# A change to a kernel

A Trainium2 kernel in raw Bass. Each change is traced through the code before it is run; then its result is given, and at the end why.

## The inputs

From the reference program:

~~~python
kernel_name = 'mk_cond_resid_d2_seqx_r2_108ed7'
~~~

The reference program's inputs, by name, type and shape:

~~~text
x: float32 [8, 512, 2048]
itok_B_4_50: int32 [8]
condB_scale: float32 [8]
itok_Bx4096x4096_0_255: int32 [8, 2048, 2048]
condB_wscale: float32 [8]
itok_Bx4096_0_255: int32 [8, 2048]
condB_bscale: float32 [8]
_lenS: int32 [8]
L0_cond_A: float32 [64, 2048, 16]
L0_cond_B: float32 [64, 16, 2048]
L1_cond_weight: float32 [2048, 2048]
L1_cond_bias: float32 [2048]
~~~

## The kernel

This version passes the check below. Parts that the changes do not touch are left out, as marked.

~~~python
def build_program(nc, x, ids, scale, wq, wscale, bq, bscale, zp, lora_a, lora_b, weight, bias, out):
    import concourse.bass as bass
    from concourse import mybir
    from contextlib import ExitStack
    F32, F32R, F16 = mybir.dt.float32, mybir.dt.float32r, mybir.dt.float16
    BF16, I32 = mybir.dt.bfloat16, mybir.dt.int32
    ALU, ACT, AX = mybir.AluOpType, mybir.ActivationFunctionType, mybir.AxisListType
    P = 128
    BATCHES, SEQ, D = x.shape
    OUTS = weight.shape[0]
    ADAPTERS = wq.shape[0]
    RANK = lora_a.shape[2]
    KB = D // P
    BLOCKS = BATCHES * SEQ // P
    PER_BATCH = SEQ // P
    HALF = OUTS // 2
    TILE = 512
    ROWS = HALF // P
    PIECE = 1024
    PIECES = D // PIECE * ADAPTERS
    WQ_SLOTS = 4
    GROUP = 4
    GROUPS = KB // GROUP
    TR_BANKS, ACC_BANKS = 4, 2
    GP = 256
    FIRST = 8
    STEPS = HALF // GP
    STACK = 4 * RANK + 2
# ... lines 29 to 31 left out
    x_v = x.rearrange("b (t p) i -> (b t) p i", p=P)
# ... lines 33 to 36 left out
    g_dram = nc.dram_tensor("g_stack", (BATCHES, 4 * RANK, OUTS), F32).ap()
    gb_dram = nc.dram_tensor("bias_stack", (2, OUTS), F32).ap()
    bt_dram = nc.dram_tensor("b_parts", (BATCHES + 1, P, KB * 2 * RANK), F16).ap()
    a_dram = nc.dram_tensor("a_parts", (P, 2 * KB * P), F16).ap()
    ctx = ExitStack()
    with ctx:
        def sb(name, shape, dt):
            return ctx.enter_context(nc.sbuf_tensor(name, shape, dt))
        def sem(name):
            return ctx.enter_context(nc.semaphore(name))
        vt0 = sb("vt0", [P, 2, KB, HALF], F16)
        half1 = sb("half1", [P, 2 * KB * HALF], F16)
        vt1 = half1[:].rearrange("p (s k o) -> p s k o", s=2, k=KB)
        vt = [vt0, vt1]
        space = half1[:].bitcast(F32)
        a_nat = space[:, 0:D].rearrange("p (k c) -> p k c", k=KB)
# ... lines 53 to 64 stand in the diff
        v_nat = sb("v_nat", [P, D], F32)
        junk = sb("junk", [P, PIECE], BF16)
        g_f = sb("g_f", [P, GP], F32)
        g_hi = sb("g_hi", [P, GP], F32R)
        g_lo = sb("g_lo", [P, GP], F32R)
        g_st = sb("g_st", [STACK, OUTS], F32R)
        v_inv = sb("v_inv", [P, OUTS], BF16)
        out_sb = sb("out_sb", [P, 2, TILE], F32)
        bt = sb("bt", [P, KB, 2 * RANK], F16)
# ... lines 74 to 76 left out
        t_lo = sb("t_lo", [P, RANK], F32)
        t_f = sb("t_f", [P, RANK], F32)
        t_st = sb("t_st", [P, STACK], F32R)
        t_t = sb("t_t", [STACK, FIRST, P], F32R)
# ... lines 81 to 91 left out
        b_col = sb("b_col", [P, OUTS // P], F32)
# ... lines 93 to 95 left out
        x_sc = sb("x_sc", [P, FIRST, 2], F32)
# ... lines 97 to 100 left out
        acc = [ctx.enter_context(nc.psum_tensor(f"acc{i}", [P, TILE], F32)) for i in range(ACC_BANKS)]
        tr = [ctx.enter_context(nc.psum_tensor(f"tr{i}", [P, TILE], F32)) for i in range(TR_BANKS)]
        g_ps = ctx.enter_context(nc.psum_tensor("g_ps", [P, TILE], F32))
        misc = ctx.enter_context(nc.psum_tensor("misc", [P, TILE], F32))
        t_ps = misc[:, 0:2 * RANK]
        tt_ps = misc[0:STACK, 32:160]
        asum_ps = misc[:, 416:417]
        inv_ps, brow_ps = g_ps[:, 0:128], g_ps[0:2, 128:256]
        bq_ps, bias_ps, abc_ps = g_ps[:, 0:128], g_ps[:, 128:144], g_ps[:, 256:384]
        ids_in, small_in, a_in, b_in, x_in, w_in = map(sem, ("ids_in", "small_in", "a_in", "b_in", "x_in", "w_in"))
        wq_in = [sem(f"wq_in{s}") for s in range(WQ_SLOTS)]
        ident_ok, coef_ok, bq_ok, bqt_ok = map(sem, ("ident_ok", "coef_ok", "bq_ok", "bqt_ok"))
        b_abs, b_scale, b_scaled = map(sem, ("b_abs", "b_scale", "b_scaled"))
        a_absd, a_sum, a_diag, a_bc, a_scaled, a_hi, a_lo = map(
            sem, ("a_absd", "a_sum", "a_diag", "a_bc", "a_scaled", "a_hi", "a_lo"))
        bt_out, bt_in, a_out, a_back = map(sem, ("bt_out", "bt_in", "a_out", "a_back"))
        wq_used, v_sum, v_abs, v_scale, v_scaled, v_diag, v_bc, v_row, gb_out = map(
            sem, ("wq_used", "v_sum", "v_abs", "v_scale", "v_scaled", "v_diag", "v_bc", "v_row", "gb_out"))
        x_abs, x_scale, x_scaled = map(sem, ("x_abs", "x_scale", "x_scaled"))
        tr_done, hi_done, tr_free = map(sem, ("tr_done", "hi_done", "tr_free"))
        t_done, t_split, tt_done, tt_ok = map(sem, ("t_done", "t_split", "tt_done", "tt_ok"))
        g_done, g_free, g_ok, g_out, gs_in = map(sem, ("g_done", "g_free", "g_ok", "g_out", "gs_in"))
        tile_done, acc_free = map(sem, ("tile_done", "acc_free"))
# ... lines 124 to 146 stand in the diff
        class Phase:
            def __init__(self, first, batches, chunks, before, rows):
                self.first, self.batches, self.chunks, self.rows = first, batches, chunks, rows
                self.c = len(chunks)
                if self.c == 2:
                    self.at = {(0, 12): "x", (1, 2): "x", (1, 6): "x", (1, 10): "x"}
                else:
# ... lines 154 to 167 stand in the diff
                order = sorted(at.items())
                seen = {"x": 0, "v": 0}
                for n, ((c, k), kind) in enumerate(order):
                    if c == ci:
# ... lines 172 to 184 stand in the diff
            return bank[:].rearrange("p (m c) -> p m c", m=GROUP)
        def store_g(eng, piece):
            eng.wait_ge(g_ok, piece + 1)
            for dup in range(2):
                for part, src in enumerate((g_hi, g_lo)):
                    r0 = (2 * part + dup) * RANK
                    eng.dma_start(g_dram[:, r0:r0 + RANK, piece * GP:(piece + 1) * GP],
                                  src[:].bitcast(F32)).then_inc(g_out, 16)
        def first_tile(n):
# ... lines 194 to 203 stand in the diff
                    if not (isinstance(r, int) and r * PIECES + n < WQ_SLOTS):
                        sp.wait_ge(wq_used, r * PIECES + n - WQ_SLOTS + 1)
# ... lines 206 to 212 stand in the diff
                n = sp.value_load(ids_sb[0:1, b:b + 1], min_val=0, max_val=lora_a.shape[0] - 1)
                sp.dma_start(b_nat[b * RANK:(b + 1) * RANK, :],
# ... lines 215 to 227 stand in the diff
            for piece in range(STEPS, 2 * STEPS):
                store_g(sp, piece)
            sp.wait_ge(g_out, 16 * 4 * OUTS // GP)
        @block.gpsimd
        def _(pool):
# ... lines 233 to 238 left out
            def load_bt(b):
                pool.dma_start(bt_flat, bt_dram[bass.ds(b, 1)].rearrange("b p c -> (b p) c")).then_inc(bt_in, 16)
# ... lines 241 to 243 left out
            load_bt(1)
            def load_first_stacks(step):
                cols = slice(step * GP, (step + 1) * GP)
                pool.wait_ge(g_out, 16 * 4 * (step + 1))
                pool.wait_ge(gb_out, 16 * 2 * (step + 1))
                for b in range(FB):
                    to = slice(b * HALF + step * GP, b * HALF + (step + 1) * GP)
                    pool.dma_start(g_st[0:4 * RANK, to].bitcast(F32), g_dram[b, :, cols]).then_inc(gs_in, 16)
                    pool.dma_start(g_st[4 * RANK:STACK, to].bitcast(F32), gb_dram[:, cols]).then_inc(gs_in, 16)
            load_first_stacks(0)
            for n in range(STEPS * FIRST):
                step, q = first_tile(n)
                if n == PER_BATCH:
                    pool.wait_ge(t_done, 2 * PER_BATCH)
                    load_bt(2)
                if q == FIRST - 2 and step < STEPS - 1:
                    load_first_stacks(step + 1)
                pool.wait_ge(acc_free, n + ACC_BANKS + 1)
# ... lines 262 to 277 stand in the diff
                            pool.wait_ge(acc_free, n + t + ACC_BANKS + 1)
                            pool.dma_start(
                                out_v[bass.ds(b * PER_BATCH + j, 1), :, c * TILE:(c + 1) * TILE].rearrange(
                                    "t p o -> (t p) o"), out_sb[:, t % 2, :]).then_inc(out_free[t % 2], 16)
                            if j == PER_BATCH - 1 and ci == 0:
                                pool.wait_ge(t_done, ph.q0 + it * PER_BATCH + PER_BATCH)
                                load_bt(b + 1)
            phase(p2)
            phase(p3)
            phase(p4)
            last = p4.after()[1]
            for s in range(2):
                pool.wait_ge(out_free[s], 16 * (last // 2))
# ... lines 291 to 298 stand in the diff
                        act.drain()
                    s = act.activation(junk[:], src[:, h * PIECE:(h + 1) * PIECE], ACT.Abs,
                                       bias=c0[:] if done is v_abs else 0.0,
                                       accum_out=sums[:, col + h:col + h + 1])
                s.then_inc(done, 1)
# ... lines 304 to 313 stand in the diff
            def v_hi(half, r, m, g, bank):
                o = (r - half * ROWS) * P
                hi(g, bank, vt[half][:, 0, m * GROUP:(m + 1) * GROUP, bass.ds(o, P)])
            def v_rows(r, first=False):
                act.wait_ge(v_bc, r + 1)
                act.activation(v_inv[:, bass.ds(r * P, P)], inv_ps, ACT.Copy)
                if not first:
                    act.wait_ge(gb_out, 16 * r)
# ... lines 322 to 333 stand in the diff
                act.wait_ge(tt_done, q + 1)
                act.activation(t_t[:, slot, :], tt_ps, ACT.Copy).then_inc(tt_ok, 1)
            for i, src in enumerate((scale, wscale, bscale)):
                act.dma_start(small[:, i, :], src.rearrange("(o a) -> o a", o=1).to_broadcast([P, ADAPTERS])
                              ).then_inc(small_in, 16)
            act.dma_start(zp_i[:], zp.rearrange("(o a) -> o a", o=1).to_broadcast([P, ADAPTERS])).then_inc(small_in, 16)
# ... lines 340 to 350 stand in the diff
                        act.wait_ge(tr_done, g + m + 1)
                        act.activation(
# ... lines 353 to 385 stand in the diff
            act.wait_ge(a_out, 16)
            def batch(ph, it, loads):
                q0, g0 = ph.q0 + it * PER_BATCH, ph.g0 + it * ph.groups
                for j in range(PER_BATCH):
# ... lines 390 to 398 stand in the diff
                                if m == GROUPS - 1:
# ... lines 400 to 407 stand in the diff
                batch(p2, it, lambda q: q)
            for it in range(p3.batches):
                batch(p3, it, lambda q: q % BLOCKS)
            with act.Fori(0, p4.batches) as it:
                batch(p4, it, lambda q: q - BLOCKS)
            act.wait_ge(x_in, 16 * (p4.after()[0] + 2))
        @block.vector
        def _(dve):
            def pow2(total, s, inv):
                ti, bi = total.bitcast(I32), bits[:].bitcast(I32)
                dve.drain()
                dve.tensor_scalar(bi, ti, EXP_MASK, None, ALU.bitwise_and)
                dve.drain()
# ... lines 421 to 425 left out
            def lo(g, bank, dst, part_hi):
                dve.wait_ge(hi_done, g + 1)
                dve.tensor_tensor(dst, group_view(tr[bank]), part_hi, ALU.subtract).then_inc(tr_free, 1)
            def x_pow2(q, slot):
                dve.wait_ge(x_abs, q + 1)
                dve.tensor_tensor(tot[:], sums[:, 0:1], sums[:, 1:2], ALU.add)
                pow2(tot[:], x_sc[:, slot, 0:1], x_sc[:, slot, 1:2]).then_inc(x_scale, 1)
            def x_lo(dst, m, g, bank):
                ks = slice(m * GROUP, (m + 1) * GROUP)
                lo(g, bank, dst[:, 1, ks, :], dst[:, 0, ks, :])
            def v_terms(r, pieces, v=v_nat[:]):
                for n in pieces:
                    a, h = n // 2, n % 2
                    if n == 0:
                        dve.wait_ge(w_in, 16 * (r + 1))
                    dve.wait_ge(wq_in[n % WQ_SLOTS], 16 * (r * (PIECES // WQ_SLOTS) + n // WQ_SLOTS + 1))
                    if n >= 2:
                        dve.wait_ge(wq_used, r * PIECES + n - 1)
# ... lines 444 to 446 left out
                if n == PIECES - 1:
                    dve.wait_ge(wq_used, (r + 1) * PIECES)
                    own = v[:, bass.ds(r * P, P)]
                    dve.tensor_tensor(own, own, ident[:], ALU.add).then_inc(v_sum, 1)
            def v_pow2(r):
                dve.wait_ge(v_abs, r + 1)
                dve.tensor_tensor(tot[:], sums[:, 2:3], sums[:, 3:4], ALU.add)
                pow2(tot[:], v_sc[:, 0:1], v_sc[:, 1:2])
                dve.drain()
                dve.tensor_scalar(v_sc[:, 2:3], c0[:], v_sc[:, 0:1], None, ALU.mult).then_inc(v_scale, 1)
                dve.tensor_scalar(diag[:], ident[:], v_sc[:, 1:2], None, ALU.mult)
                dve.tensor_scalar(b_tmp[:], b_col[:, bass.ds(r, 1)], v_sc[:, 0:1], None, ALU.mult)
                dve.drain()
                dve.tensor_copy(b_pair[:, 0:1], b_tmp[:])
                dve.drain()
                dve.tensor_tensor(b_pair[:, 1:2], b_tmp[:], b_pair[:, 0:1].bitcast(F32),
                                  ALU.subtract).then_inc(v_diag, 1)
            def v_lo(half, r, m, g, bank):
# ... lines 465 to 467 left out
            def t_parts(q, slot):
# ... lines 469 to 480 left out
            def evacuate(n, pair, parity, slot, cols):
                dve.wait_ge(tile_done, n + 2)
                if not (isinstance(pair, int) and pair == 0):
                    dve.wait_ge(out_free[parity], 16 * pair)
# ... lines 485 to 488 left out
            def g_parts(pieces):
                for n in pieces:
                    at, done = (0, n + 1) if n < STEPS else (n % 2 * GP, STEPS + (n - STEPS) // 2 + 1)
                    dve.wait_ge(g_done, done)
                    if n:
                        dve.wait_ge(g_out, 16 * 4 * n)
                    dve.tensor_scalar(g_f[:], g_ps[:, at:at + GP], a_sc[:, 1:2], b_sc[:, 1:2],
                                      ALU.mult, ALU.mult).then_inc(g_free, 1)
# ... lines 497 to 499 left out
                    dve.tensor_tensor(g_lo[:], g_f[:], g_hi[:].bitcast(F32), ALU.subtract).then_inc(g_ok, 1)
            dve.memset(tot[:], 0.0).then_inc(tr_free, TR_BANKS)
            dve.memset(bits[:], 0.0).then_inc(acc_free, ACC_BANKS)
            dve.wait_ge(small_in, 16 * 6)
# ... lines 504 to 513 left out
            dve.tensor_scalar(b_col[:], bias_ps, c0[:], None, ALU.add)
            for a in range(ADAPTERS):
                dve.drain()
                dve.scalar_tensor_tensor(b_col[:], bq_ps[:, a * KB:(a + 1) * KB], coef[:, 1, a:a + 1], b_col[:],
# ... lines 518 to 528 stand in the diff
                        dve.tensor_tensor(bt_all[:, :, ks, 0:RANK].rearrange("p b k r -> p k b r"),
# ... lines 530 to 561 stand in the diff
                    evacuate(i, i // 2, i % 2, q, slice(step * GP, (step + 1) * GP))
            def tile_out(ph, it, t, c, slot):
                evacuate(ph.n0 + it * ph.tiles + t, ph.n0 // 2 + it * (ph.tiles // 2) + t // 2, t % 2,
                         slot, slice(c * TILE, (c + 1) * TILE))
            def batch(ph, it):
                q0, g0 = ph.q0 + it * PER_BATCH, ph.g0 + it * ph.groups
                for j in range(PER_BATCH):
                    for ci, c in enumerate(ph.chunks):
                        t = j * ph.c + ci
                        if t:
                            tile_out(ph, it, t - 1, ph.chunks[(ci - 1) % ph.c], (j - (ci == 0)) % 2)
                        if ci == 0:
                            t_parts(q0 + j, j % 2)
                            x_pow2(q0 + j + 1, (j + 1) % 2)
                        r = ROWS + it * 2 + j // 2
                        if ph.rows:
# ... lines 578 to 590 stand in the diff
            g_parts(range(STEPS, 2 * STEPS))
            with dve.Fori(0, p3.batches) as it:
                batch(p3, it)
            with dve.Fori(0, p4.batches) as it:
                batch(p4, it)
        @block.tensor
        def _(pe):
            def group(g, bank, src, m):
                pe.wait_ge(tr_free, g + 1)
                for i in range(GROUP):
                    k = m * GROUP + i
                    last = pe.transpose(tr[bank][:, i * P:(i + 1) * P], src[:, k * P:(k + 1) * P], ident[:])
                last.then_inc(tr_done, 1)
            def v_spread(r, pieces):
                if pieces:
                    pe.wait_ge(g_free, pieces)
# ... lines 607 to 609 left out
            def g_product(a_parts, v, size, done, rows, groups):
                pe.wait_ge(v_row, rows)
                pe.wait_ge(tr_free, TR_BANKS + groups)
                if done:
                    pe.wait_ge(g_free, done)
                for k in range(KB):
                    for s, (pa, pv) in enumerate(((0, 0), (0, 1), (1, 0))):
                        last = pe.matmul(g_ps[:, 0:size], a_parts[:, pa, k, :], v[:, pv, k, :],
                                         start=(k == 0 and s == 0), stop=(k == KB - 1 and s == 2))
                last.then_inc(g_done, 1)
            def t_product(q, x_t, groups):
                pe.wait_ge(tr_free, TR_BANKS + groups)
                if not (isinstance(q, int) and q == 0):
                    pe.wait_ge(tt_ok, q)
                for k in range(KB):
                    pe.matmul(t_ps, x_t[:, 0, k, :], bt[:, k, :], start=(k == 0), stop=False)
                    last = pe.matmul(t_ps[:, RANK:], x_t[:, 1, k, :], bt[:, k, RANK:],
                                     start=False, stop=(k == KB - 1))
                last.then_inc(t_done, 1)
            def tt_turn(q):
                pe.wait_ge(t_split, q + 1)
                pe.transpose(tt_ps, t_st[:].bitcast(F32), ident[:]).then_inc(tt_done, 1)
            pe.wait_ge(ident_ok, 2)
            pe.wait_ge(bq_ok, 1)
            pe.transpose(bq_ps, bq_f[:], ident[:])
# ... lines 635 to 664 stand in the diff
                        pe.wait_ge(a_lo, 1)
                    g_product(a_first, vt0[:, :, :, i * GP:(i + 1) * GP], GP, i, 2 * i + 2,
                              first_group["v_turn", 2 * i + 1] + GROUPS)
                elif kind == "tile":
                    step, q = first_tile(i)
                    bank = acc[i % ACC_BANKS][:, 0:GP]
                    pe.wait_ge(acc_free, i + 1)
                    for k in range(KB):
                        for s, (px, pv) in enumerate(((0, 0), (0, 1), (1, 0))):
                            pe.matmul(bank, xt_first[q][:, px, k, :], vt0[:, pv, k, step * GP:(step + 1) * GP],
                                      start=(k == 0 and s == 0), stop=False)
                    pe.wait_ge(tt_ok, q + 1)
                    if q == 0:
                        pe.wait_ge(gs_in, 16 * 2 * FB * (step + 1))
                    at = q // PER_BATCH * HALF + step * GP
                    pe.matmul(bank, t_t[:, q, :], g_st[:, at:at + GP], start=False, stop=True
                              ).then_inc(tile_done, 1)
            def batch(ph, it):
                n = ph.n0 + it * ph.tiles
                q0, g0 = ph.q0 + it * PER_BATCH, ph.g0 + it * ph.groups
                for j in range(PER_BATCH):
                    slot = j % 2
                    if j == 0:
                        pe.wait_ge(bt_in, 16 * (ph.s0 + it + 1))
                    t_product(q0 + j, xt[:, slot], g0 + sum(ph.per_block(i) for i in range(j)))
                    for ci, c in enumerate(ph.chunks):
                        t = j * ph.c + ci
                        jobs = {k: (kind, m, g) for k, kind, m, g in ph.jobs(j, ci)}
                        bank = acc[t % ACC_BANKS]
                        half, col = c * TILE // HALF, c * TILE % HALF
                        pe.wait_ge(acc_free, n + t + 1)
                        for k in range(KB):
                            if k in jobs:
                                kind, m, g = jobs[k]
                                if kind == "x" and m == 0:
                                    pe.wait_ge(x_scaled, q0 + j + 2)
                                if kind == "v" and m == 0:
                                    pe.wait_ge(v_scaled, ROWS + it * 2 + j // 2 + 1)
                                group(g0 + g, g % TR_BANKS, x_nat if kind == "x" else v_nat, m)
                            if ci == 0 and k == KB // 2:
                                tt_turn(q0 + j)
                            for s, (px, pv) in enumerate(((0, 0), (0, 1), (1, 0))):
                                pe.matmul(bank[:], xt[:, slot, px, k, :], vt[half][:, pv, k, col:col + TILE],
                                          start=(k == 0 and s == 0), stop=False)
                        if ph.rows and j % 2 == 1 and ci == 1:
# ... lines 710 to 717 stand in the diff
                batch(p2, it)
            pe.wait_ge(a_back, 16)
            for c in range(HALF // TILE):
                g_product(a_again, vt1[:, :, :, c * TILE:(c + 1) * TILE], TILE, STEPS + 2 * c, 2 * ROWS, p3.g0)
            with pe.Fori(0, p3.batches) as it:
                batch(p3, it)
            with pe.Fori(0, p4.batches) as it:
                batch(p4, it)
def kernel(x, itok_B_4_50, condB_scale, itok_Bx4096x4096_0_255, condB_wscale, itok_Bx4096_0_255,
# ... lines 727 to 731 left out
    given = {
        "x": x, "ids": itok_B_4_50, "scale": condB_scale, "wq": itok_Bx4096x4096_0_255,
# ... lines 734 to 745 left out
~~~

## The check

Each version is built for the chip and then run in the instruction-level simulator with its race detector on. The run must end, and the outputs must be finite and agree with the reference within bounds. A version can fail by a data race, a semaphore race, a deadlock, NaN or inf, wrong values, a read of memory that it has not written, or a refusal by the build. The simulator fills memory that was never written with NaN and refuses most reads of bytes that still belong to an earlier tile. The race detector takes semaphore waits and drains, with what follows from them, as order. Queue order serves between TensorE's matmuls and transposes, except in the row-tile case below; on another engine it does not order a compute instruction's write after an earlier compute instruction's read, whatever the distance. It also counts as data races, when nothing orders them, two engines on one PSUM bank and 32-partition quadrant, reads included; two matmuls from different row tiles of one tiling mode into one bank and quadrant; and two Pool instructions in which different Q7 cores both read or both write the same 16 partitions, the cores being counted from each operand's start partition. A wait on an engine's compute instruction covers its earlier compute instructions. Most reads of SBUF or PSUM bytes last written under another tensor's name are refused, padding included.

## Change 1, to the kernel above

~~~diff
--- before.py
+++ after.py
@@ -53,12 +53,14 @@
         a_abs = space[:, D:2 * D].rearrange("p (k c) -> p k c", k=KB)
         b_nat = space[:, 2 * D:3 * D]
         bt_all = half1[:, 6 * D:8 * D].rearrange("p (b k c) -> p b k c", b=BATCHES, k=KB)
+        x_nat = sb("x_nat", [P, D], F32)
         xt = sb("xt", [P, 2, 2, KB, P], F16)
         xt_more = half1[:, 0:12 * D].rearrange("p (b s k c) -> p b s k c", b=6, s=2, k=KB)
         xt_first = [xt[:, 0], xt[:, 1]] + [xt_more[:, i] for i in (4, 5, 3, 2, 1, 0)]
+        x_places = [x_nat[:], space[:, 5 * D:6 * D], x_nat[:], space[:, 0:D]]
+        x_places += [x_nat[:], space[:, 0:D], x_nat[:], x_nat[:], x_nat[:]]
         v_other = space[:, 6 * D:7 * D]
         a_first = half1[:, 14 * D:16 * D].rearrange("p (s k c) -> p s k c", s=2, k=KB)
-        x_nat = sb("x_nat", [P, D], F32)
         wq_sb = sb("wq_sb", [P, WQ_SLOTS, PIECE], I32)
         a_again = wq_sb[:].rearrange("p s c -> p (s c)").bitcast(F16)[:, 0:2 * D].rearrange(
             "p (s k c) -> p s k c", s=2, k=KB)
@@ -124,23 +126,29 @@
         out_free = [sem("out_free0"), sem("out_free1")]
         SETUP_GROUPS = GROUPS * (1 + FIRST + 1 + ROWS)
         NB = BATCHES // 2
-        first_steps = [(2, "b", 0), (4, "a", 0)]
+        first_steps = [(1, "b_abs", 0), (3.5, "b_scale", 0), (4, "b_turn", 0), (8, "b_lo", 0), (8.5, "b_out", 0),
+                       (9.5, "a_abs", 0), (10, "a_sum", 0), (12.5, "a_scale", 0), (13, "a_spread", 0),
+                       (14.5, "a_scaled", 0), (16.5, "a_hi", 0), (20.5, "a_lo", 0), (22, "a_out", 0)]
         for r in range(ROWS):
+            end = (r + 1) * PIECES
             first_steps += [(r * PIECES + n, "terms", (r, n)) for n in range(0, PIECES, 2)]
-            first_steps += [((r + 1) * PIECES + 1, "v_prepare", r), ((r + 1) * PIECES + 7, "v_turn", r)]
-        for q, at in enumerate((7, 13, 21, 29, 35, 43, 49, 55, 163)):
-            first_steps += [(at, "x", q)]
+            first_steps += [(end + 0.5, "v_abs", r), (end + 3, "v_scale", r), (end + 3.1, "v_turn", r),
+                            (end + 7.5, "v_lo", r), (end + 8, "v_spread", r), (end + 8.2, "v_rows", r)]
+        for q in range(FIRST + 1):
+            at = 9 + 8 * q if q < FIRST else 152
+            first_steps += [(at, "x_abs", q), (at + 2.5, "x_scale", q), (at + 3, "x_turn", q),
+                            (at + 7.5, "x_lo", q)]
             if q < FIRST:
-                first_steps += [(at + 3, "t", q), (at + 5, "tt", q)]
+                first_steps += [(at + 8, "t", q), (at + 10, "t_parts", q), (at + 11, "tt", q)]
         for step in range(STEPS):
-            at = 2 * (step + 1) * PIECES
-            first_steps += [(at + 7.5, "g", step), (at + 11, "g_store", step)]
+            end = 2 * (step + 1) * PIECES
+            first_steps += [(end + 8.9, "g", step), (end + 14, "g_parts", step), (end + 15, "g_store", step)]
         for n in range(STEPS * FIRST):
-            first_steps += [(44 + 4 * n, "tile", n), (44 + 4 * n + 5, "evacuate", n)]
+            first_steps += [(49 + 4 * n, "tile", n), (49 + 4 * n + 5, "evacuate", n)]
         first_steps = [(kind, i) for _, kind, i in sorted(first_steps, key=lambda s: s[0])]
         first_group, count = {}, 0
         for kind, i in first_steps:
-            if kind in ("b", "x", "v_turn"):
+            if kind in ("b_turn", "x_turn", "v_turn"):
                 first_group[kind, i] = count
                 count += GROUPS
         assert count == SETUP_GROUPS
@@ -154,14 +162,16 @@
                     self.at = {(1, 4): "x", (1, 12): "x", (2, 4): "x", (2, 12): "x"}
                 self.tiles = PER_BATCH * self.c
                 self.groups = PER_BATCH * GROUPS + rows * GROUPS
-                self.q0, self.n0, self.g0, self.s0 = before
+                self.q0, self.n0, self.g0, self.s0, self.l0 = before
             def after(self):
                 return (self.q0 + self.batches * PER_BATCH, self.n0 + self.batches * self.tiles,
-                        self.g0 + self.batches * self.groups, self.s0 + self.batches)
+                        self.g0 + self.batches * self.groups, self.s0 + self.batches,
+                        self.l0 + self.batches * self.c * 2)
             def jobs(self, j, ci):
                 at = dict(self.at)
-                if self.rows and j % 2 == 1 and ci == 1:
-                    at.update({(1, 4): "v", (1, 8): "v", (1, 12): "v", (1, 14): "v"})
+                if self.rows and j % 2 == 1:
+                    at = {(0, 12): "x", (1, 1): "x", (1, 3): "v", (1, 5): "v", (1, 6): "x", (1, 8): "v",
+                          (1, 10): "x", (1, 12): "v"}
                 found = []
                 per_block = [self.per_block(i) for i in range(j)]
                 base = sum(per_block)
@@ -172,13 +182,18 @@
                         found.append((k, kind, seen[kind], base + n))
                     seen[kind] += 1
                 return found
+            def free_for_row(self, i):
+                last = [g for j in range(2 * i) for ci in range(self.c) for _, kind, _, g in self.jobs(j, ci)
+                        if kind == "v"]
+                if i == 0:
+                    return self.free_for_row(2) - self.groups
+                return max(last) + 1
             def per_block(self, j):
                 return GROUPS * (2 if self.rows and j % 2 == 1 else 1)
         FB = FIRST // PER_BATCH
-        p2 = Phase(FB, NB, (0, 1), (FIRST, STEPS * FIRST, SETUP_GROUPS, FB), 2)
+        p2 = Phase(FB, NB, (0, 1), (FIRST, STEPS * FIRST, SETUP_GROUPS, FB, STEPS * FB * 2), 2)
         p3 = Phase(FB + NB, BATCHES - FB - NB, (0, 1, 2, 3), p2.after(), 0)
         p4 = Phase(0, FB + NB, (2, 3), p3.after(), 0)
-        GS_FIRST = STEPS * FB * 2
         assert NB * p2.rows == ROWS
         block = ctx.enter_context(nc.Block())
         def group_view(bank):
@@ -194,10 +209,10 @@
             return n // FIRST, n % FIRST
         @block.sync
         def _(sp):
-            def load_row(r, v, ahead, pieces=range(PIECES)):
+            def load_row(r, v, free, pieces=range(PIECES)):
                 if 0 in pieces:
-                    if not (isinstance(r, int) and r <= ahead):
-                        sp.wait_ge(v_row, r - ahead)
+                    if not (isinstance(free, int) and free == 0):
+                        sp.wait_ge(tr_done, free)
                     sp.dma_start(v, w_v[bass.ds(r, 1)].rearrange("r p i -> (r p) i")).then_inc(w_in, 16)
                 for n in pieces:
                     a, h = n // 2, n % 2
@@ -206,7 +221,7 @@
                     sp.dma_start(wq_sb[:, n % WQ_SLOTS, :],
                                  wq_v[a, bass.ds(r, 1), :, h * PIECE:(h + 1) * PIECE].rearrange(
                                      "r p i -> (r p) i")).then_inc(wq_in[n % WQ_SLOTS], 16)
-            load_row(0, v_nat[:], 1, range(WQ_SLOTS))
+            load_row(0, v_nat[:], 0, range(WQ_SLOTS))
             sp.dma_start(ids_sb[:], ids.rearrange("(a b) -> a b", a=1)).then_inc(ids_in, 16)
             sp.wait_ge(ids_in, 16)
             for b in range(BATCHES):
@@ -215,13 +230,12 @@
                              lora_b[bass.ds(n, 1)].rearrange("n r i -> (n r) i")).then_inc(b_in, 16)
                 sp.dma_start(a_nat[:, :, b * RANK:(b + 1) * RANK],
                              a_v[bass.ds(n, 1)].rearrange("n p k r -> (n p) k r")).then_inc(a_in, 16)
-            load_row(0, v_nat[:], 1, range(WQ_SLOTS, PIECES))
-            load_row(1, v_other, 1)
-            with sp.Fori(1, ROWS // 2) as pair:
-                load_row(pair * 2, v_nat[:], 1)
-                load_row(pair * 2 + 1, v_other, 1)
-            with sp.Fori(ROWS, 2 * ROWS) as r:
-                load_row(r, v_nat[:], 0)
+            load_row(0, v_nat[:], 0, range(WQ_SLOTS, PIECES))
+            for r in range(1, ROWS):
+                load_row(r, v_other if r % 2 else v_nat[:], first_group["v_turn", r - 2] + GROUPS if r > 1 else 0)
+            with sp.Fori(0, p2.batches) as it:
+                for i in range(2):
+                    load_row(ROWS + it * 2 + i, v_nat[:], p2.g0 + it * p2.groups + p2.free_for_row(i))
             sp.wait_ge(wq_used, 2 * ROWS * PIECES)
             sp.dma_start(wq_sb[:].rearrange("p s c -> p (s c)").bitcast(F16)[:, 0:2 * D],
                          a_dram).then_inc(a_back, 16)
@@ -262,16 +276,19 @@
                 pool.dma_start(out_v[q, :, step * GP:(step + 1) * GP], out_sb[:, n % 2, 0:GP]
                                ).then_inc(out_free[n % 2], 16)
             def phase(ph):
-                cols = slice(ph.chunks[0] * TILE, (ph.chunks[-1] + 1) * TILE)
                 pool.wait_ge(g_out, 16 * 4 * ((ph.chunks[-1] + 1) * TILE // GP))
                 pool.wait_ge(gb_out, 16 * (ph.chunks[-1] + 1) * TILE // P)
                 with pool.Fori(0, ph.batches) as it:
                     b = it + ph.first
                     n = ph.n0 + it * ph.tiles
                     pool.wait_ge(tile_done, n + 1)
-                    pool.dma_start(g_st[0:4 * RANK, cols].bitcast(F32), g_dram[bass.ds(b, 1), :, cols].rearrange(
-                        "b r o -> (b r) o")).then_inc(gs_in, 16)
-                    pool.dma_start(g_st[4 * RANK:STACK, cols].bitcast(F32), gb_dram[:, cols]).then_inc(gs_in, 16)
+                    for c in ph.chunks:
+                        cols = slice(c * TILE, (c + 1) * TILE)
+                        pool.dma_start(g_st[0:4 * RANK, cols].bitcast(F32),
+                                       g_dram[bass.ds(b, 1), :, cols].rearrange("b r o -> (b r) o")
+                                       ).then_inc(gs_in, 16)
+                        pool.dma_start(g_st[4 * RANK:STACK, cols].bitcast(F32), gb_dram[:, cols]
+                                       ).then_inc(gs_in, 16)
                     for j in range(PER_BATCH):
                         for ci, c in enumerate(ph.chunks):
                             t = j * ph.c + ci
@@ -291,8 +308,8 @@
             pool.wait_ge(bt_in, 16 * (p4.after()[3] + 1))
         @block.scalar
         def _(act):
-            def load_x(blk):
-                act.dma_start(x_nat[:], x_v[bass.ds(blk, 1)].rearrange("t p i -> (t p) i")).then_inc(x_in, 16)
+            def load_x(blk, place=x_nat[:]):
+                act.dma_start(place, x_v[bass.ds(blk, 1)].rearrange("t p i -> (t p) i")).then_inc(x_in, 16)
             def abs_sums(src, col, done):
                 for h in range(2):
                     if h:
@@ -304,10 +321,11 @@
             def hi(g, bank, dst):
                 act.wait_ge(tr_done, g + 1)
                 act.activation(dst, group_view(tr[bank]), ACT.Copy).then_inc(hi_done, 1)
-            def v_prepare(r, v=v_nat[:]):
+            def v_abs_sums(r, v):
                 act.drain()
                 act.wait_ge(v_sum, r + 1)
                 abs_sums(v, 2, v_abs)
+            def v_to_scale(r, v):
                 act.wait_ge(v_scale, r + 1)
                 act.activation(v, v, ACT.Identity, bias=v_sc[:, 2:3],
                                scale=v_sc[:, 0:1]).then_inc(v_scaled, 1)
@@ -322,12 +340,13 @@
                 act.activation(b_row[:], brow_ps, ACT.Copy).then_inc(v_row, 1)
                 act.wait_ge(v_row, r + 1)
                 act.dma_start(gb_dram[:, bass.ds(r * P, P)], b_row[:].bitcast(F32)).then_inc(gb_out, 16)
-            def x_prepare(q, scale_slot):
+            def x_abs_sums(q, place=x_nat[:]):
                 act.drain()
                 act.wait_ge(x_in, 16 * (q + 1))
-                abs_sums(x_nat, 0, x_abs)
+                abs_sums(place, 0, x_abs)
+            def x_to_scale(q, scale_slot, place=x_nat[:]):
                 act.wait_ge(x_scale, q + 1)
-                act.activation(x_nat[:], x_nat[:], ACT.Copy, scale=x_sc[:, scale_slot, 0:1]).then_inc(x_scaled, 1)
+                act.activation(place, place, ACT.Copy, scale=x_sc[:, scale_slot, 0:1]).then_inc(x_scaled, 1)
             def x_hi(dst, m, g, bank):
                 hi(g, bank, dst[:, 0, m * GROUP:(m + 1) * GROUP, :])
             def tt_copy(q, slot):
@@ -340,11 +359,13 @@
             act.dma_start(bq_i[:], bq.rearrange("a (r p) -> (a r) p", p=P)).then_inc(small_in, 16)
             act.dma_start(bias_rows[:], bias.rearrange("(r p) -> r p", p=P)).then_inc(small_in, 16)
             load_x(0)
+            load_x(1, x_places[1])
             for kind, i in first_steps:
                 g = first_group.get((kind, i))
-                if kind == "b":
+                if kind == "b_abs":
                     act.wait_ge(b_in, 16 * BATCHES)
                     abs_sums(b_nat, 4, b_abs)
+                elif kind == "b_turn":
                     act.wait_ge(b_scale, 1)
                     act.activation(b_nat, b_nat, ACT.Copy, scale=b_sc[:, 0:1]).then_inc(b_scaled, 1)
                     for m in range(GROUPS):
@@ -353,33 +374,43 @@
                             bt_all[:, :, m * GROUP:(m + 1) * GROUP, RANK:].rearrange("p b k r -> p k b r"),
                             tr[m][:].rearrange("p (k b r) -> p k b r", k=GROUP, b=BATCHES),
                             ACT.Copy).then_inc(hi_done, 1)
-                elif kind == "a":
-                    act.wait_ge(tr_free, TR_BANKS + first_group["b", 0] + GROUPS)
+                elif kind == "b_out":
+                    act.wait_ge(tr_free, TR_BANKS + first_group["b_turn", 0] + GROUPS)
                     act.dma_start(bt_dram[0:BATCHES].rearrange("b p c -> p b c"),
                                   bt_all.rearrange("p b k c -> p b (k c)")).then_inc(bt_out, 16)
                     act.dma_start(bt_dram[BATCHES], bt_all[:, 0].rearrange("p k c -> p (k c)")
                                   ).then_inc(bt_out, 16)
+                elif kind == "a_abs":
                     act.wait_ge(a_in, 16 * BATCHES)
                     act.activation(a_abs, a_nat, ACT.Abs).then_inc(a_absd, 1)
+                elif kind == "a_hi":
                     act.wait_ge(a_scaled, 1)
                     act.activation(a_first[:, 0], a_nat, ACT.Copy).then_inc(a_hi, 1)
+                elif kind == "a_out":
                     act.wait_ge(a_hi, 1)
                     act.wait_ge(a_lo, 1)
                     act.dma_start(a_dram, half1[:, 14 * D:16 * D]).then_inc(a_out, 16)
-                elif kind == "x":
+                elif kind == "x_abs":
+                    x_abs_sums(i, x_places[i])
+                elif kind == "x_turn":
+                    x_to_scale(i, i % FIRST, x_places[i])
                     if i == 4:
                         act.wait_ge(bt_out, 32)
-                    x_prepare(i, i % FIRST)
                     for m in range(GROUPS):
                         x_hi(xt_first[i % FIRST], m, g + m, (g + m) % TR_BANKS)
-                    load_x(i + 1)
+                    if i + 2 < FIRST - 1:
+                        load_x(i + 2, x_places[i + 2])
+                    elif i >= FIRST - 2:
+                        load_x(i + 1)
                 elif kind == "tt":
                     tt_copy(i, i)
-                elif kind == "v_prepare":
-                    v_prepare(i, v_other if i % 2 else v_nat[:])
+                elif kind == "v_abs":
+                    v_abs_sums(i, v_other if i % 2 else v_nat[:])
                 elif kind == "v_turn":
+                    v_to_scale(i, v_other if i % 2 else v_nat[:])
                     for m in range(GROUPS):
                         v_hi(0, i, m, g + m, (g + m) % TR_BANKS)
+                elif kind == "v_rows":
                     v_rows(i, i == 0)
                 elif kind == "g_store":
                     store_g(act, i)
@@ -390,9 +421,13 @@
                     q = q0 + j
                     for ci in range(ph.c):
                         if ci == 0:
-                            x_prepare(q + 1, (j + 1) % 2)
+                            x_abs_sums(q + 1)
+                            x_to_scale(q + 1, (j + 1) % 2)
                             tt_copy(q, j % 2)
                         r = ROWS + it * 2 + j // 2
+                        if ph.rows and j % 2 == 1 and ci == 0:
+                            v_abs_sums(r, v_nat[:])
+                            v_to_scale(r, v_nat[:])
                         for k, kind, m, g in ph.jobs(j, ci):
                             if kind == "x":
                                 x_hi(xt[:, (j + 1) % 2], m, g0 + g, g % TR_BANKS)
@@ -400,8 +435,6 @@
                                     load_x(loads(q + 2))
                             else:
                                 v_hi(1, r, m, g0 + g, g % TR_BANKS)
-                        if ph.rows and j % 2 == 1 and ci == 0:
-                            v_prepare(r)
                         if ph.rows and j % 2 == 1 and ci == 1:
                             v_rows(r)
             with act.Fori(0, p2.batches) as it:
@@ -518,11 +551,12 @@
                                          ALU.mult, ALU.add)
             dve.drain()
             for kind, i in first_steps:
-                g = first_group.get((kind, i))
-                if kind == "b":
+                g = first_group.get((kind.split("_")[0] + "_turn", i))
+                if kind == "b_scale":
                     dve.wait_ge(b_abs, 1)
                     dve.tensor_tensor(tot[:], sums[:, 4:5], sums[:, 5:6], ALU.add)
                     pow2(tot[:], b_sc[:, 0:1], b_sc[:, 1:2]).then_inc(b_scale, 1)
+                elif kind == "b_lo":
                     for m in range(GROUPS):
                         ks = slice(m * GROUP, (m + 1) * GROUP)
                         dve.wait_ge(hi_done, g + m + 1)
@@ -530,32 +564,35 @@
                                           tr[m][:].rearrange("p (k b r) -> p k b r", k=GROUP, b=BATCHES),
                                           bt_all[:, :, ks, RANK:].rearrange("p b k r -> p k b r"),
                                           ALU.subtract).then_inc(tr_free, 1)
-                elif kind == "a":
+                elif kind == "a_scale":
                     dve.wait_ge(a_sum, 1)
                     dve.tensor_copy(sums[:, 6:7], asum_ps)
                     pow2(sums[:, 6:7], a_sc[:, 0:1], a_sc[:, 1:2])
                     dve.drain()
                     dve.tensor_scalar(diag[:], ident[:], a_sc[:, 0:1], None, ALU.mult).then_inc(a_diag, 1)
+                elif kind == "a_scaled":
                     dve.wait_ge(a_bc, 1)
                     spread = abc_ps.rearrange("p (k c) -> p k c", k=1).to_broadcast([P, KB, P])
                     dve.tensor_tensor(a_nat, a_nat, spread, ALU.mult).then_inc(a_scaled, 1)
+                elif kind == "a_lo":
                     dve.wait_ge(a_hi, 1)
                     dve.tensor_tensor(a_first[:, 1], a_nat, a_first[:, 0], ALU.subtract).then_inc(a_lo, 1)
                 elif kind == "terms":
                     r, n = i
                     v_terms(r, (n, n + 1), v_other if r % 2 else v_nat[:])
-                elif kind == "v_prepare":
+                elif kind == "v_scale":
                     v_pow2(i)
-                elif kind == "v_turn":
+                elif kind == "v_lo":
                     for m in range(GROUPS):
                         v_lo(0, i, m, g + m, (g + m) % TR_BANKS)
-                elif kind == "x":
+                elif kind == "x_scale":
                     x_pow2(i, i % FIRST)
+                elif kind == "x_lo":
                     for m in range(GROUPS):
                         x_lo(xt_first[i % FIRST], m, g + m, (g + m) % TR_BANKS)
-                elif kind == "t":
+                elif kind == "t_parts":
                     t_parts(i, i)
-                elif kind == "g":
+                elif kind == "g_parts":
                     g_parts((i,))
                 elif kind == "evacuate":
                     step, q = first_tile(i)
@@ -578,13 +615,13 @@
                             share = (range(0, 6), range(6, 12), range(12, PIECES), ())[(j % 2) * 2 + ci]
                             if len(share):
                                 v_terms(r, share)
+                        if ph.rows and (j % 2) * 2 + ci == 2:
+                            v_pow2(r)
                         for k, kind, m, g in ph.jobs(j, ci):
                             if kind == "x":
                                 x_lo(xt[:, (j + 1) % 2], m, g0 + g, g % TR_BANKS)
                             else:
                                 v_lo(1, r, m, g0 + g, g % TR_BANKS)
-                        if ph.rows and (j % 2) * 2 + ci == 2:
-                            v_pow2(r)
                 tile_out(ph, it, ph.tiles - 1, ph.chunks[-1], (PER_BATCH - 1) % 2)
             with dve.Fori(0, p2.batches) as it:
                 batch(p2, it)
@@ -635,30 +672,32 @@
             pe.transpose(bias_ps, bias_rows[:], ident[0:OUTS // P, 0:OUTS // P]).then_inc(bqt_ok, 1)
             for kind, i in first_steps:
                 g = first_group.get((kind, i))
-                if kind == "b":
+                if kind == "b_turn":
                     pe.wait_ge(b_scaled, 1)
                     for m in range(GROUPS):
                         group(g + m, (g + m) % TR_BANKS, b_nat, m)
-                elif kind == "a":
+                elif kind == "a_sum":
                     pe.wait_ge(a_absd, 1)
                     for k in range(KB):
                         last = pe.matmul(asum_ps, a_abs[:, k, :], ones[:, 0:1], start=(k == 0), stop=(k == KB - 1))
                     last.then_inc(a_sum, 1)
+                elif kind == "a_spread":
                     pe.wait_ge(a_diag, 1)
                     pe.matmul(abc_ps, ones[:], diag[:], start=True, stop=True).then_inc(a_bc, 1)
-                elif kind == "x":
+                elif kind == "x_turn":
                     pe.wait_ge(x_scaled, i + 1)
                     for m in range(GROUPS):
-                        group(g + m, (g + m) % TR_BANKS, x_nat, m)
+                        group(g + m, (g + m) % TR_BANKS, x_places[i], m)
                 elif kind == "t":
                     pe.wait_ge(bt_in, 16 * (i // PER_BATCH + 1))
-                    t_product(i, xt_first[i], first_group["x", i] + GROUPS)
+                    t_product(i, xt_first[i], first_group["x_turn", i] + GROUPS)
                 elif kind == "tt":
                     tt_turn(i)
                 elif kind == "v_turn":
                     pe.wait_ge(v_scaled, i + 1)
                     for m in range(GROUPS):
                         group(g + m, (g + m) % TR_BANKS, v_other if i % 2 else v_nat, m)
+                elif kind == "v_spread":
                     v_spread(i, i // 2)
                 elif kind == "g":
                     if i == 0:
@@ -710,8 +749,8 @@
                             v_spread(ROWS + it * 2 + j // 2, STEPS)
                         if ci == 0:
                             pe.wait_ge(tt_ok, q0 + j + 1)
-                            if j == 0:
-                                pe.wait_ge(gs_in, 16 * GS_FIRST + 32 * (ph.s0 - FB + it + 1))
+                        if j == 0:
+                            pe.wait_ge(gs_in, 16 * ph.l0 + it * (32 * ph.c) + 32 * (ci + 1))
                         pe.matmul(bank[:], t_t[:, slot, :], g_st[:, c * TILE:(c + 1) * TILE],
                                   start=False, stop=True).then_inc(tile_done, 1)
             with pe.Fori(0, p2.batches) as it:
~~~

### Trace

1. The hunks in order.
- Buffers: `x_nat` moves up. `x_places` names `x_nat`, `space[:, 5*D:6*D]` and `space[:, 0:D]`.
- Schedule: `first_steps` is split finer, with new times, and `first_group` is keyed by `_turn` names.
- Phase: gains `l0`, new job places and `free_for_row`. `GS_FIRST` goes.
- sync: `load_row` waits on `tr_done` in place of `v_row`.
- gpsimd: the `g_st` load is cut per chunk, two DMAs each on `gs_in`.
- scalar: `load_x` takes a place, `load_x(1, x_places[1])` follows `load_x(0)`, and the abs and scale helpers are split.
- vector: branches split, and `v_pow2` moves before the jobs.
- tensor: branches split, with a `gs_in` wait per chunk at j == 0.

2. Sizes. `x` is [8, 512, 2048], so D is 2048 and `KB` 16, with `GROUP` 4. Taking OUTS 2048 gives HALF 1024, STEPS 4 and ROWS 8. `SETUP_GROUPS` = 4*(1+8+1+8) = 72. The schedule counts one b turn, nine x turns and eight v turns, 18 turns of 4, which is 72. The assert holds.

3. Do the new x places overlap live data? In F16 columns of `half1`, `space[:, 5D:6D]` is 10D:12D. That is `xt_more` 5, which is `xt_first[3]`. x1 is transposed before x3's `x_hi` writes there, and that hi waits for a `tr_done` after x1's on PE. `space[:, 0:D]` is 0:2D, which is `a_nat` and later `xt_first[7]`. x5 is turned before x7 is written. No overlap there.

4. Does `load_x(3, x_places[3])` overwrite `a_nat` too early? It is issued by act in `x_turn` 1, time 9+8+3 = 20. DVE's `a_lo` reads `a_nat` at 20.5, and act waits for `a_lo` only in `a_out` at 22. The groups decide. `v_turn` 0 is at 16+3.1 = 19.1, so its four groups come just before those of `x_turn` 1. PE's `pe.wait_ge(tr_free, g + 1)`, with four credits at the start, makes the first x1 group wait for the first `v_lo` of row 0, at 23.5 on DVE, after `a_lo`. Act then waits for that group's `tr_done`. The wait covers DVE's earlier instructions, so the load is ordered by `tr_free`.

5. Places reloaded: x2 into `x_nat` after `x_turn` 0, x4 after `x_turn` 2, x5 into `space[:, 0:D]` after `x_turn` 3, x6 after `x_turn` 4. i = 5 loads nothing, i = 6 loads x7, i = 7 loads x8, i = 8 loads x9. Each follows the last `tr_done` wait on the same place. Ten loads, 0 to 9, leave the phase count unchanged.

6. Which waits tell the x loads apart? Act issues
`load_x(0)`
`load_x(1, x_places[1])`
back to back, both `.then_inc(x_in, 16)`. Then `x_abs` 0 does `act.wait_ge(x_in, 16 * (q + 1))`, that is 16. With both in flight, the reachable total is 32, and 16 can be made of load 1's increments, or of a mix. The Trainium skill's DMA page says that completion is not FIFO per issuing engine, and that two DMAs in flight on one semaphore let a wait pass before the earlier has landed. Nothing else printed stands between the loads and `abs_sums(place, 0, x_abs)`: b's steps wait for `b_in`, `b_scale`, `tr_done` and `tr_free`, none of which follows from x_in. So the wait for 16 does not prove `x_nat` filled.

7. Does it recur? After `x_turn` 0 act issues load 2 while load 1 may be in flight. `x_abs` 1 waits for 32, which load 0 plus load 2 can also give. The same holds for 48 with loads 2 and 3. The old code had one load in flight, `load_x(i + 1)` after x i was used, so its waits were unambiguous.

8. `gs_in`. `l0` for p2 is 4*2*2 = 16, base 256, which equals the setup's 4 steps * 4 DMAs * 16. In p2 trip 0, pool issues four DMAs without a wait between: chunk 0 rows 0:4R, chunk 0 rows to STACK, then chunk 1 twice. PE at ci 0 waits for 256 + 32 = 288. The reachable total is 320. The 32 can be made up in part of increments of chunk 1's DMAs, with chunk 0's DMAs not fully landed. At ci 1 the wait is 320, the full total. p3 has four chunks, so 32, 64 and 96 of 128 are all partial. The totals agree over trips: p2 adds 64 a trip, p3 128, p4 64, matching `self.c * 2`. The old wait took the complete batch. A second place of the same kind.

9. Do the other shared DMA semaphores stay single? `w_in`: row r's weight DMA is issued after row r-1's pieces. Those from the fifth on wait for `wq_used`, which follows `v_terms` of that row, itself after `dve.wait_ge(w_in, 16 * (r + 1))`. Only one is in flight. `b_in`, `a_in` and `bt_out` are waited at their totals. The wq pieces have one semaphore per slot.

10. `load_row` waits. For r = 2, `first_group["v_turn", 0] + GROUPS` is row 0's last transpose, so `v_nat` is free. Odd rows take `v_other` likewise. In p2, job order for odd j ends in v at (1, 12), so `free_for_row(2)` is the group count 24 (4 blocks * 4 + 2 * 4) and i = 0 waits for 72 + it*24. For i = 1 the last v of j = 1 gives 12. Both are met by finished groups.

11. Deadlock? In p2 with odd j, act takes `x_to_scale`, `tt_copy`, then `v_abs_sums`, waiting for `v_sum`. DVE reaches the last terms share at ci 0, then `v_pow2`, before its x job at k = 12. PE does the tt turn at k = 8 and needs only `x_scaled` and `tr_free` for (0, 12). Then act's hi and DVE's lo follow. At ci 1, v at k = 3 needs `v_scaled`, already issued. In setup, act's `a_out` at 22 needs `a_lo`, whose predecessor `a_hi` is at 16.5. Row 1's terms before it come from `load_row(1)` with free 0. No cycle appears.

12. x8's hi at 155 writes `xt[:, 0]`. Tile 24, the last step's reader with q 0, is at 49+96 = 145 on PE, before the x8 transposes, so `tr_done` covers it.

13. Ranking. The first met is `x_in` at 16 with two loads in flight, present on every run; the `gs_in` partial waits follow in p2. A detector may see the same defect as the unordered read of `x_nat`, yet the defect itself is a wait that different increments can meet. The forecast is a semaphore race.

Verdict before the run: it fails with a semaphore race (chance of passing: 7 in 100).

### Result

The version failed with a semaphore race.

~~~text
SemaphoreRace: Activation (I-1294) waits for semaphore $104 x_in >= 16, which can be met by Activation (I-1273) (incremented it to 16) and also by Activation (I-1274) (incremented it to 32): on hardware the wait may pass after either.
~~~

## Trying a fix

Steps 6 and 7 found this fault: the wait `x_in >= 16` of `x_abs` 0 can take increments of `load_x(0)` or `load_x(1, x_places[1])`, the two Activation DMAs I-1273 and I-1274. Step 8's `gs_in` slip is mended too: `x_alt` serves the `space` places and each chunk gets its own semaphore.

~~~diff
--- before.py
+++ after.py
@@ -125,4 +125,8 @@
         tile_done, acc_free = map(sem, ("tile_done", "acc_free"))
         out_free = [sem("out_free0"), sem("out_free1")]
+        x_alt = sem("x_alt")
+        gs_chunk = [sem(f"gs_chunk{c}") for c in range(OUTS // TILE)]
+        x_got = [(x_in, 16), (x_alt, 16), (x_in, 32), (x_alt, 32), (x_in, 48), (x_alt, 48)]
+        x_got += [(x_in, 16 * (q - 2)) for q in range(6, FIRST + 1)]
         SETUP_GROUPS = GROUPS * (1 + FIRST + 1 + ROWS)
         NB = BATCHES // 2
@@ -167,5 +171,5 @@
                 return (self.q0 + self.batches * PER_BATCH, self.n0 + self.batches * self.tiles,
                         self.g0 + self.batches * self.groups, self.s0 + self.batches,
-                        self.l0 + self.batches * self.c * 2)
+                        tuple(n + self.batches * (c in self.chunks) for c, n in enumerate(self.l0)))
             def jobs(self, j, ci):
                 at = dict(self.at)
@@ -192,5 +196,5 @@
                 return GROUPS * (2 if self.rows and j % 2 == 1 else 1)
         FB = FIRST // PER_BATCH
-        p2 = Phase(FB, NB, (0, 1), (FIRST, STEPS * FIRST, SETUP_GROUPS, FB, STEPS * FB * 2), 2)
+        p2 = Phase(FB, NB, (0, 1), (FIRST, STEPS * FIRST, SETUP_GROUPS, FB, (0,) * (OUTS // TILE)), 2)
         p3 = Phase(FB + NB, BATCHES - FB - NB, (0, 1, 2, 3), p2.after(), 0)
         p4 = Phase(0, FB + NB, (2, 3), p3.after(), 0)
@@ -287,7 +291,7 @@
                         pool.dma_start(g_st[0:4 * RANK, cols].bitcast(F32),
                                        g_dram[bass.ds(b, 1), :, cols].rearrange("b r o -> (b r) o")
-                                       ).then_inc(gs_in, 16)
+                                       ).then_inc(gs_chunk[c], 16)
                         pool.dma_start(g_st[4 * RANK:STACK, cols].bitcast(F32), gb_dram[:, cols]
-                                       ).then_inc(gs_in, 16)
+                                       ).then_inc(gs_chunk[c], 16)
                     for j in range(PER_BATCH):
                         for ci, c in enumerate(ph.chunks):
@@ -309,6 +313,6 @@
         @block.scalar
         def _(act):
-            def load_x(blk, place=x_nat[:]):
-                act.dma_start(place, x_v[bass.ds(blk, 1)].rearrange("t p i -> (t p) i")).then_inc(x_in, 16)
+            def load_x(blk, place=x_nat[:], done=x_in):
+                act.dma_start(place, x_v[bass.ds(blk, 1)].rearrange("t p i -> (t p) i")).then_inc(done, 16)
             def abs_sums(src, col, done):
                 for h in range(2):
@@ -341,7 +345,8 @@
                 act.wait_ge(v_row, r + 1)
                 act.dma_start(gb_dram[:, bass.ds(r * P, P)], b_row[:].bitcast(F32)).then_inc(gb_out, 16)
-            def x_abs_sums(q, place=x_nat[:]):
+            def x_abs_sums(q, place=x_nat[:], got=None):
                 act.drain()
-                act.wait_ge(x_in, 16 * (q + 1))
+                done, count = (x_in, 16 * (q - 2)) if got is None else got
+                act.wait_ge(done, count)
                 abs_sums(place, 0, x_abs)
             def x_to_scale(q, scale_slot, place=x_nat[:]):
@@ -360,5 +365,5 @@
             act.dma_start(bias_rows[:], bias.rearrange("(r p) -> r p", p=P)).then_inc(small_in, 16)
             load_x(0)
-            load_x(1, x_places[1])
+            load_x(1, x_places[1], x_got[1][0])
             for kind, i in first_steps:
                 g = first_group.get((kind, i))
@@ -392,5 +397,5 @@
                     act.dma_start(a_dram, half1[:, 14 * D:16 * D]).then_inc(a_out, 16)
                 elif kind == "x_abs":
-                    x_abs_sums(i, x_places[i])
+                    x_abs_sums(i, x_places[i], x_got[i])
                 elif kind == "x_turn":
                     x_to_scale(i, i % FIRST, x_places[i])
@@ -400,5 +405,5 @@
                         x_hi(xt_first[i % FIRST], m, g + m, (g + m) % TR_BANKS)
                     if i + 2 < FIRST - 1:
-                        load_x(i + 2, x_places[i + 2])
+                        load_x(i + 2, x_places[i + 2], x_got[i + 2][0])
                     elif i >= FIRST - 2:
                         load_x(i + 1)
@@ -444,5 +449,5 @@
             with act.Fori(0, p4.batches) as it:
                 batch(p4, it, lambda q: q - BLOCKS)
-            act.wait_ge(x_in, 16 * (p4.after()[0] + 2))
+            act.wait_ge(x_in, 16 * (p4.after()[0] - 1))
         @block.vector
         def _(dve):
@@ -751,5 +756,5 @@
                             pe.wait_ge(tt_ok, q0 + j + 1)
                         if j == 0:
-                            pe.wait_ge(gs_in, 16 * ph.l0 + it * (32 * ph.c) + 32 * (ci + 1))
+                            pe.wait_ge(gs_chunk[c], 32 * (ph.l0[c] + it + 1))
                         pe.matmul(bank[:], t_t[:, slot, :], g_st[:, c * TILE:(c + 1) * TILE],
                                   start=False, stop=True).then_inc(tile_done, 1)
~~~

Loads 1, 3 and 5 go to `x_alt`, the rest to `x_in`; on each, the next load is issued only after the wait for the one before. Later `x_in` counts drop by 48. Each chunk wait takes both of its DMAs, and the next trip's loads follow `tile_done`. The risks are a miscounted total, five more semaphores, and another fault in the reordered schedule, hidden because the run stopped early; the printed orders traced show none. Chance of passing: 77 in 100.

The patched version passed the check.

The run shows that separate counts for the `space` places and for each chunk pass the check; the patched version was not run on a chip. The patch cures the fault: loads 0 and 1 still go out together and the `g_st` loads stay cut per chunk, so no overlap is given up. The `x_alt` hunks were not run without the `gs_chunk` hunks, so the need for `gs_chunk` rests on step 8's arithmetic.

## Why change 1 failed

The rule is on the Trainium skill's DMA page: completion is not FIFO per issuing engine, so while DMAs in flight share one semaphore, a count below their full total does not tell which of them has landed. Before the change `load_x(i + 1)` was issued after block i had been waited for and transposed, so one x load was in flight. The result on a chip could be wrong: the page reports stale partitions on trn2 from such sharing, and here `abs_sums` could read an `x_nat` that has not fully landed (not run).

The trace in hindsight. The forecast was right. Step 6 decided it, naming the two loads and the wait that the message reports.

Step 2 took OUTS as 2048 without giving a reason; the code bears it out, since `b_col`, with `OUTS // P` columns, is written from `bias_ps`, which has 16. The failing run confirms step 6; it stopped before the waits of step 8, and no run shows those failing. Step 4's order through `tr_free` is borne out: the patched version adds no wait on `a_lo` before load 3, and it passed.

To carry over. When a change issues a second DMA before the first has been waited for, check whether both increment one semaphore and whether any wait is below the full total then reachable; if so, give each one in flight its own semaphore or wait for the total.
